# A change to a kernel

A Trainium2 kernel in Tile. Each change is traced through the code before it is run; then its result is given, and at the end why.

## The inputs

From the reference program:

~~~python
kernel_name = 'mk_recurrent_d2_jaxref_r8_d990b6'
~~~

The reference program's inputs, by name, type and shape:

~~~text
L0_attn_x: float32 [8, 1024, 128]
L0_attn_time_mix_k: float32 [1, 1, 128]
L0_attn_time_mix_v: float32 [1, 1, 128]
L0_attn_time_mix_r: float32 [1, 1, 128]
L0_attn_time_decay: float32 [16, 8]
L0_attn_time_first: float32 [16, 8]
L0_attn_Wk: float32 [128, 128]
L0_attn_Wv: float32 [128, 128]
L0_attn_Wr: float32 [128, 128]
L0_attn_Wo: float32 [128, 128]
L0_attn_ln_g: float32 [128]
L0_attn_ln_b: float32 [128]
L0_ffn_w_gate: float32 [352, 128]
L0_ffn_w_up: float32 [352, 128]
L0_ffn_w_down: float32 [128, 352]
L1_attn_Wq: float32 [1024, 128]
L1_attn_Wk: float32 [1024, 128]
L1_attn_Wv: float32 [1024, 128]
L1_attn_wq_conv: float32 [1024, 1, 4]
L1_attn_wk_conv: float32 [1024, 1, 4]
L1_attn_wv_conv: float32 [1024, 1, 4]
L1_attn_Wfa: float32 [128, 128]
L1_attn_Wfb: float32 [1024, 128]
L1_attn_Wb: float32 [8, 128]
L1_attn_Wga: float32 [128, 128]
L1_attn_Wgb: float32 [1024, 128]
L1_attn_A_log: float32 [8]
L1_attn_dt_bias: float32 [8, 128]
L1_attn_o_norm_w: float32 [128]
L1_attn_Wo: float32 [128, 1024]
L1_ffn_W1: float32 [4, 128, 512]
L1_ffn_b1: float32 [4, 512]
L1_ffn_W2: float32 [4, 512, 128]
L1_ffn_b2: float32 [4, 128]
L1_ffn_Wg: float32 [128, 4]
L1_ffn_bg: float32 [4]
~~~

## The kernel

This version passes the check below. Parts that the changes do not touch are left out, as marked.

~~~python
from contextlib import ExitStack
import concourse.bass as bass
import concourse.tile as tile
from concourse import mybir
from concourse._compat import with_exitstack
F32 = mybir.dt.float32
I32 = mybir.dt.int32
AF = mybir.ActivationFunctionType
ALU = mybir.AluOpType
AX = mybir.AxisListType
PSUM = bass.MemoryType.PSUM
DRAM = bass.MemoryType.DRAM
P = 128
NBP = 4
NC4 = 4
H = 8
LN_EPS = 1e-5
FI = 352
FCH = ((0, 128), (128, 128), (256, 96))
class K:
    def __init__(self, tc):
        self.tc = tc
        self.nc = tc.nc
    def t(self, pool, shape, tag, dt=F32):
        return pool.tile(shape, dt, name=tag, tag=tag)
def make_ident(nc, ident):
    nc.gpsimd.memset(ident, 0.0)
    nc.gpsimd.affine_select(out=ident, in_=ident, pattern=[[-1, P]], compare_op=ALU.not_equal,
                            fill=1.0, base=0, channel_multiplier=1)
def rsqrt(k, pool, v, n, tag):
    nc = k.nc
    y = k.t(pool, [P, n], tag + "_y")
    t = k.t(pool, [P, n], tag + "_nt")
    nc.vector.tensor_scalar(out=y.bitcast(I32), in0=v.bitcast(I32), scalar1=1, scalar2=None, op0=ALU.logical_shift_right)
    nc.vector.tensor_scalar(out=y.bitcast(I32), in0=y.bitcast(I32), scalar1=-1, scalar2=0x5F3759DF, op0=ALU.mult, op1=ALU.add)
    for _ in range(3):
        nc.gpsimd.tensor_tensor(out=t, in0=y, in1=y, op=ALU.mult)
        nc.gpsimd.tensor_tensor(out=t, in0=t, in1=v, op=ALU.mult)
        nc.gpsimd.tensor_scalar(out=t, in0=t, scalar1=-0.5, scalar2=1.5, op0=ALU.mult, op1=ALU.add)
        nc.gpsimd.tensor_tensor(out=y, in0=y, in1=t, op=ALU.mult)
    return y
# ... lines 42 to 60 left out
def load_weights(k, I, cst, c0, tmp, ps):
# ... lines 62 to 65 left out
    def w(name, shape, src=None, eng=None, pool=None):
        a = k.t(pool or cst, shape, name)
        (eng or nc.sync).dma_start(out=a, in_=src if src is not None else I[name])
        return a
# ... lines 70 to 78 left out
    dexp = k.t(c0, [P, 1], "dexp")
    nc.scalar.activation(out=dexp, in_=td, func=AF.Exp)
    nc.vector.tensor_copy(k.decay, dexp.to_broadcast([P, 256]))
    k.tf = w("tf", [P, 1], pool=c0)
# ... lines 83 to 110 left out
    for i, (o, n) in enumerate(FCH):
        pt = k.t(ps, [P, 512], "g")
        nc.tensor.transpose(pt[:n, :P], r[:, o:o + n], k.ident)
        nc.scalar.copy(k.wdq[:n, i, :], pt[:n, :P])
    k.cw = w("conv", [P, 2, H, 4])
    k.wfa = w("wfaT", [P, P])
    k.wfb = w("wfbT", [P, 1024])
# ... lines 118 to 120 left out
    k.negA = k.t(cst, [P, H], "negA")
    nc.scalar.activation(out=k.negA, in_=al, func=AF.Exp)
    nc.vector.tensor_scalar(out=k.negA, in0=k.negA, scalar1=-1.0, scalar2=None, op0=ALU.mult)
    k.dt = w("dt", [P, H])
# ... lines 125 to 129 left out
def value_weights(k, I, D, pool):
    nc = k.nc
    for i in range(4):
        wv = k.t(pool, [P, 256], "wv0")
        nc.sync.dma_start(out=wv, in_=I["wqkvT"][:, 2, 256 * i:256 * i + 256])
        cv = k.t(pool, [P, 4, 256], "cv0")
        nc.sync.dma_start(out=cv, in_=I["convv"][:, :, 256 * i:256 * i + 256].to_broadcast([P, 4, 256]))
        nc.vector.tensor_tensor(out=cv, in0=cv, in1=wv.unsqueeze(1).to_broadcast([P, 4, 256]), op=ALU.mult)
        nc.sync.dma_start(out=D["wv"][i], in_=cv)
def layer0(k, I, D, ctx):
    tc, nc = k.tc, k.nc
    wk = ctx.enter_context(tc.tile_pool(name="p1", bufs=2))
    st1 = ctx.enter_context(tc.tile_pool(name="p1s", bufs=2))
    ps = ctx.enter_context(tc.tile_pool(name="ps1", bufs=8, space=PSUM))
# ... lines 144 to 147 left out
    G = lambda: k.t(ps, [P, 512], "g")
    for bp in range(NBP):
        prev = None
        for c in range(NC4):
# ... lines 152 to 167 left out
            for i in range(3):
# ... lines 169 to 171 left out
                nc.tensor.matmul(q3, lhsT=k.w0b[:, i, :], rhs=xnT[:, :, 0:256], start=False, stop=True)
                pr.append(q)
            kk = k.t(wk, [P, 512], "k0")
            nc.scalar.copy(kk, pr[0])
# ... lines 176 to 188 left out
            for j in range(4):
                nc.tensor.transpose(po[:, P * j:P * j + P], o[:, P * j:P * j + P], k.ident)
            mv = stats(k, st1, [po[:, P * j:P * j + P] for j in range(4)], "lno")
            vo = k.t(st1, [P, 4], "vo")
            nc.vector.tensor_scalar(out=vo, in0=mv[:, :, 1], scalar1=LN_EPS, scalar2=None, op0=ALU.add)
# ... lines 194 to 208 left out
            for j in range(4):
                pg, pu = G(), G()
                nc.tensor.matmul(pg[:, :FI], lhsT=xqT[:, P * j:P * j + P], rhs=k.wgq[:, 0, :], start=True, stop=True)
                nc.tensor.matmul(pu[:, :FI], lhsT=xqT[:, P * j:P * j + P], rhs=k.wgq[:, 1, :], start=True, stop=True)
                nc.scalar.activation(out=h[:, j, :], in_=pg[:, :FI], func=AF.Silu)
                nc.vector.tensor_tensor(out=h[:, j, :], in0=h[:, j, :], in1=pu[:, :FI], op=ALU.mult)
            hv = h.rearrange("p j f -> p (j f)")
# ... lines 216 to 228 left out
            gg = k.t(wk, [P, 512], "g0")
            nc.scalar.activation(out=gg, in_=pd, func=AF.Silu)
            sv = s.rearrange("p j c -> p (j c)")
            nc.vector.tensor_mul(gg, gg, sv)
# ... lines 233 to 242 left out
            nc.sync.dma_start(out=D["xTp"][:, 2 * bp:2 * bp + 2, 3 + 256 * c:3 + 256 * c + 256], in_=xp)
def stats(k, pool, srcs, tag):
    nc = k.nc
    n = len(srcs)
    st = k.t(pool, [P, n, 6], tag + "_st")
    mv = k.t(pool, [P, n, 2], tag + "_mv")
    for j, s in enumerate(srcs):
        nc.vector.bn_stats(out=st[:, j, :], in_=s)
        nc.vector.bn_aggr(out=mv[:, j, :], in_=st[:, j, :])
    return mv
def layernorm(k, pool, wk, x, tag):
    nc = k.nc
    mv = stats(k, pool, [x[:, j, :] for j in range(4)], tag)
    v = k.t(pool, [P, 4], tag + "_v")
    nc.vector.tensor_scalar(out=v, in0=mv[:, :, 1], scalar1=LN_EPS, scalar2=None, op0=ALU.add)
    rs = rsqrt(k, pool, v, 4, tag)
    xn = k.t(wk, [P, 4, P], tag + "_xn")
    for j in range(4):
        nc.vector.tensor_scalar(out=xn[:, j, :], in0=x[:, j, :], scalar1=mv[:, j, 0:1], scalar2=rs[:, j:j + 1],
                                op0=ALU.subtract, op1=ALU.mult)
    return xn
def view(a, off, dims):
    return bass.AP(tensor=a.tensor, offset=a.offset + off, ap=[a.ap[0], *dims])
class Attn:
    def __init__(self, k, I, D, out, ctx):
        self.k, self.I, self.D, self.out = k, I, D, out
        tc, nc = k.tc, k.nc
        E = ctx.enter_context
        pool = lambda name, bufs, **kw: E(tc.tile_pool(name=name, bufs=bufs, **kw))
        self.sb = pool("sb", 1)
        self.pj = pool("pj", 1, space=PSUM)
        self.lv = pool("lv", 1, space=PSUM)
        self.ep = pool("ep", 1, space=PSUM)
        self.gp = pool("gp", 2, space=PSUM)
        self.st = pool("st", 2, space=PSUM)
        self.dr = pool("dr2", 2, space=DRAM)
        self.S = [self.t([P, H, P], "S%d" % b) for b in range(2)]
        self.vf = [self.t([P, 8, P], "vf%d" % i) for i in range(2)]
        self.af = [self.t([P, 8, P], "af%d" % i) for i in range(2)]
        self.vt = self.t([P, 8, 64], "vt")
        self.vb = self.t([P, 1024], "vb")
        self.U = self.t([P, 1024], "U")
        for a in self.vf + self.af + [self.vt, self.vb, self.U]:
            nc.gpsimd.memset(a, 0.0)
        nc.gpsimd.memset(self.vb[:, 0:1024:33], 1.0)
        self.nv = 0
        self.last = None
    def t(self, shape, tag, bufs=1):
        return self.sb.tile(shape, F32, name=tag, tag=tag, bufs=bufs)
    def G(self):
        return self.k.t(self.gp, [P, 512], "g")
    def E(self):
        return self.k.t(self.ep, [P, 512], "e")
    def Q(self):
        return self.k.t(self.st, [P, 512], "q")
    def tab(self, inst):
        if self.last is not None:
            self.k.tc.add_manual_dep(inst.ins, self.last.name,
                                     mybir.DependencyInfo(mybir.DependencyClass.NoSync, mybir.DependencyReason.DATA),
                                     reason="table order")
        self.last = inst.ins
    def run(self, batches):
        todo = [(n, i) for n in range(len(batches)) for i in range(4)]
        Bs = {}
        def batch(n):
            if n not in Bs:
                Bs[n] = self.prep(batches[n])
            return Bs[n]
        ahead = 5
        def do(f, p):
            if 0 <= p < len(todo):
                f(batch(todo[p][0]), todo[p][1])
        for p in range(-ahead - 2, len(todo)):
            do(self.gates, p)
            do(self.state, p)
            do(self.decays, p + ahead + 1)
            do(self.softplus, p + ahead + 2)
            do(self.levels, p + ahead)
            if p % 4 != 3:
                do(self.merge, p + 1)
            do(self.expert, p)
            do(self.output, p)
            if p % 4 == 3:
                do(self.merge, p + 1)
            do(self.keys, p + ahead + 1)
            do(self.values, p + 1)
    def prep(self, g):
        k, nc = self.k, self.k.nc
        bp, c = g // 4, g % 4
        B = {"g": g}
        xp = B["xp"] = self.t([P, 2, 260], "xp", 3)
        nc.sync.dma_start(out=xp, in_=self.D["xTp"][:, 2 * bp:2 * bp + 2, 256 * c:256 * c + 260])
        fa = B["fa"] = self.t([P, 512], "fa")
        pf = self.E()
        nc.tensor.matmul(pf.rearrange("p (b t) -> p b t", b=2), lhsT=k.wfa, rhs=xp[:, :, 4:260], start=True, stop=True)
        nc.scalar.copy(fa, pf)
        pb = self.E()
        for j in range(4):
            nc.tensor.matmul(pb[:, 8 * j:8 * j + 8], lhsT=self.tok(xp, j), rhs=k.wb, start=True, stop=True)
        be = B["beta"] = self.t([P, 4, H], "beta", 3)
        bv = be.rearrange("p j h -> p (j h)")
        self.tab(nc.scalar.activation(out=bv, in_=pb[:, :32], func=AF.Sigmoid))
        B["ssk"] = self.t([P, H, 4], "ssk", 3)
        B["ssq"] = self.t([P, H, 4], "ssq", 3)
        dt = lambda shape, tag: self.k.t(self.dr, shape, tag)
        B["dM"] = dt([4, 8, 4, 32, 162], "dM")
        B["dB"] = dt([4, P, 8, 96], "dB")
        B["dK"] = dt([4, P, 8, P], "dK")
        B["pairs"] = [{} for _ in range(4)]
        return B
    @staticmethod
    def tok(xp, j, shift=0):
        o = 3 - shift + P * (j % 2)
        return xp[:, j // 2, o:o + P]
    def keys(self, B, i):
        k, nc = self.k, self.k.nc
        V = nc.vector
        r = B["pairs"][i]
        F = r["F"] = self.t([P, 2, 2, 512], "F", 6)
        wd = r["wd"] = self.t([P, 2, 8], "wd", 3)
        w2 = self.t([P, 2, 256], "wqk")
        nc.sync.dma_start(out=w2, in_=self.I["wqkvT"][:, 0:2, 256 * i:256 * i + 256])
        for hl in range(2):
            h = 2 * i + hl
            for n in range(2):
                q = 1 - n
                pp = k.t(self.pj, [P, 2, 512], "pj")
                for b in range(2):
                    nc.tensor.matmul(pp[:, b, :259], lhsT=w2[:, q, P * hl:P * hl + P], rhs=B["xp"][:, b, 0:259], start=True, stop=True)
                yt = self.t([P, 512], "y", 3)
                y = yt.rearrange("p (b t) -> p b t", b=2)
                w = k.cw[:, q, h, :]
                nc.scalar.activation(out=y, in_=pp[:, :, 3:259], func=AF.Copy, scale=w[:, 3:4])
                for j in range(3):
                    V.scalar_tensor_tensor(out=y, in0=pp[:, :, j:j + 256], scalar=w[:, j:j + 1], in1=y, op0=ALU.mult, op1=ALU.add)
                self.tab(nc.scalar.activation(out=F[:, n, hl, :], in_=yt, func=AF.Silu))
        for hl in range(2):
            h = 2 * i + hl
            pp = k.t(self.pj, [P, 2, 512], "pj")
            pk, pq = pp[:, 0, :], pp[:, 1, :]
            for j in range(4):
                cs = slice(P * j, P * j + P)
                nc.tensor.transpose(pk[:, cs], F[:, 0, hl, cs], k.ident)
                nc.tensor.transpose(pq[:, cs], F[:, 1, hl, cs], k.ident)
            kn = self.t([P, 512], "y", 3)
            nc.scalar.copy(kn, pk)
            jk = self.t([P, P], "junk")
            jd = self.t([P, P], "junkd")
            for j in range(4):
                cs = slice(P * j, P * j + P)
                nc.scalar.activation(out=jk, in_=pk[:, cs], func=AF.Square, accum_out=B["ssk"][:, h, j:j + 1])
                nc.scalar.activation(out=jk, in_=pq[:, cs], func=AF.Square, accum_out=B["ssq"][:, h, j:j + 1])
                V.scalar_tensor_tensor(out=jd, in0=pq[:, cs], scalar=1.0, in1=kn[:, cs], op0=ALU.mult,
                                       op1=ALU.mult, accum_out=wd[:, 1, 4 * hl + j:4 * hl + j + 1])
        v = self.t([P, 8], "kv_v", 2)
        V.tensor_scalar(out=v, in0=B["ssk"][:, 2 * i:2 * i + 2, :].rearrange("p h j -> p (h j)"), scalar1=128e-6,
                        scalar2=None, op0=ALU.add)
        rv = self.t([P, 8], "kv_r", 2)
        V.reciprocal(rv, v)
        V.tensor_tensor(out=wd[:, 0].rearrange("p (h j) -> p h j", h=2), in0=rv.rearrange("p (h j) -> p h j", h=2),
                        in1=B["beta"][:, :, 2 * i:2 * i + 2].rearrange("p j h -> p h j"), op=ALU.mult)
        y = rsqrt(k, self.sb, v, 8, "kv")
        ik = r["ik"] = self.t([P, 8], "ik", 8)
        nc.gpsimd.tensor_tensor(out=ik, in0=y, in1=v, op=ALU.mult)
    def softplus(self, B, i):
        k, nc = self.k, self.k.nc
        V = nc.vector
        r = B["pairs"][i]
        RR = r["sp"] = self.t([P, 1024], "R")
        EE = self.t([P, 1024], "E")
        for hl in range(2):
            h = 2 * i + hl
            cs = slice(512 * hl, 512 * hl + 512)
            pz = self.E()
            nc.tensor.matmul(pz, lhsT=k.wfb[:, P * h:P * h + P], rhs=B["fa"], start=True, stop=True)
            dt = k.dt[:, h:h + 1]
            nc.scalar.activation(out=EE[:, cs], in_=pz, func=AF.Abs, bias=dt)
            nc.scalar.activation(out=RR[:, cs], in_=pz, func=AF.Relu, bias=dt)
        self.tab(nc.scalar.activation(out=EE, in_=EE, func=AF.Exp, scale=-1.0))
        for hl in range(2):
            cs = slice(512 * hl, 512 * hl + 512)
            L = self.t([P, 512], "L")
            self.tab(nc.scalar.activation(out=L, in_=EE[:, cs], func=AF.Ln, bias=1.0))
            V.tensor_add(RR[:, cs], RR[:, cs], L)
            L = self.t([P, 512], "L")
            V.tensor_scalar(out=L, in0=EE[:, cs], scalar1=1.0, scalar2=-1.0, op0=ALU.add, op1=ALU.add)
            V.tensor_sub(EE[:, cs], EE[:, cs], L)
        V.tensor_add(RR, RR, EE)
    def decays(self, B, i):
        k, nc = self.k, self.k.nc
        r = B["pairs"][i]
        a = r["a"] = self.t([P, 1024], "a", 2)
        for hl in range(2):
            h = 2 * i + hl
            cs = slice(512 * hl, 512 * hl + 512)
            self.tab(nc.scalar.activation(out=a[:, cs], in_=r["sp"][:, cs], func=AF.Exp, scale=k.negA[:, h:h + 1]))
    def levels(self, B, i):
        k, nc = self.k, self.k.nc
        V = nc.vector
        r = B["pairs"][i]
        F, tot = r["F"], r["a"]
        M = self.t([P, 8, 162], "M")
        nc.scalar.copy(M[:, :, 80:162:81], r["wd"].rearrange("p q u -> p u q"))
        KB = self.t([P, 1024], "KB")
        A = self.t([P, 8, 96], "A")
        V.tensor_tensor(out=KB, in0=F[:, 0].rearrange("p h t -> p (h t)"), in1=tot, op=ALU.mult)
        Fm = F.rearrange("p i h t -> p i (h t)")
        for l in range(7):
            hh = 1 << l
            if l % 2 == 0:
                la = k.t(self.lv, [P, 512], "lv")
            for u in range(8):
                o = la[:, 256 * (l % 2) + 32 * u:256 * (l % 2) + 32 * u + 32]
                if l < 5:
                    for qd in range(4):
                        cs = slice(P * u + 32 * qd, P * u + 32 * qd + 32)
                        rh = Fm[:, :, cs].rearrange("p i (n s t) -> p i n s t", s=2, t=hh)[:, :, :, 1, :]
                        nc.tensor.matmul(o[32 * qd:32 * qd + 32].rearrange("p (i n t) -> p i n t", i=2, t=hh),
                                         lhsT=KB[:, cs], rhs=rh, start=True, stop=True, tile_position=(0, 32 * qd))
                else:
                    if l == 6:
                        o = la[:, 64 * u:64 * u + 64]
                    for b in range(0, P, 2 * hh):
                        L = slice(P * u + b, P * u + b + hh)
                        R = slice(P * u + b + hh, P * u + b + 2 * hh)
                        nc.tensor.matmul(o[b:b + hh], lhsT=KB[:, L], rhs=Fm[:, 1, R], start=True, stop=True,
                                         tile_position=(0, b))
                        nc.tensor.matmul(o[b + hh:b + 2 * hh], lhsT=Fm[:, 0, R], rhs=KB[:, L], start=True, stop=True,
                                         tile_position=(0, b + hh))
            nb = 512 // hh
            tl, tr = tot[:, 0:2 * nb:2], tot[:, 1:2 * nb:2]
            Fr = Fm.rearrange("p i (n s t) -> p i n s t", s=2, t=hh)[:, :, :, 1, :]
            V.tensor_tensor(out=Fr, in0=Fr, in1=view(tl, 0, [[0, 2], [2, nb], [0, hh]]), op=ALU.mult)
            Kl = KB.rearrange("p (n s t) -> p n s t", s=2, t=hh)[:, :, 0, :]
            V.tensor_tensor(out=Kl, in0=Kl, in1=tr.unsqueeze(2).to_broadcast([P, nb, hh]), op=ALU.mult)
            nt = self.t([P, nb], "tot%d" % l, 8 if l == 6 else 1)
            V.tensor_tensor(out=nt, in0=tl, in1=tr, op=ALU.mult)
            tot = nt
            if l % 2 == 1:
                lv = la.rearrange("p (l u i e) -> p i l u e", l=2, u=8, i=2)
                for q in range(2):
                    o = 81 * q + 16 * (l - 1)
                    if l < 5:
                        nc.scalar.copy(M[:, :, o:o + 32].rearrange("p u (l e) -> p l u e", l=2), lv[:, q])
                    else:
                        nc.scalar.copy(M[:, :, o:o + 16], lv[:, q, 0])
            if l == 5:
                nc.scalar.copy(A[:, :, 0:32], la[:, 256:512].rearrange("p (u e) -> p u e", u=8))
            if l == 6:
                nc.scalar.copy(A[:, :, 32:96], la.rearrange("p (u e) -> p u e", u=8))
        r["gam"] = tot
        for qd in range(4):
            nc.sync.dma_start(out=B["dM"][i, :, qd].rearrange("u s e -> s u e"), in_=M[32 * qd:32 * qd + 32])
        nc.sync.dma_start(out=B["dB"][i], in_=A)
        kb = self.t([P, 8, P], "kbw")
        for hl in range(2):
            pk = k.t(self.lv, [P, 512], "lv")
            for j in range(4):
                nc.tensor.transpose(pk[:, P * j:P * j + P], KB[:, 512 * hl + P * j:512 * hl + P * j + P], k.ident)
            nc.scalar.copy(kb[:, 4 * hl:4 * hl + 4, :], pk.rearrange("p (u d) -> p u d", u=4))
        nc.sync.dma_start(out=B["dK"][i], in_=kb)
        if i == 3:
            self.solve(B)
    def solve(self, B):
        k, nc = self.k, self.k.nc
        V = nc.vector
        dM = B["dM"].rearrange("i u q s e -> (i u q) s e")
        U, vb = self.U, self.vb
        w = self.t([P, 32], "w")
        wn = self.t([P, 32], "wn")
        vb3 = vb.rearrange("p (a b) -> p a b", a=32)
        def fill(q):
            for half in range(2):
                pk = self.t([P, 16 * 81], "pk")
                nc.sync.dma_start(out=pk.rearrange("p (s e) -> p s e", s=16), in_=dM[:, 16 * half:16 * half + 16, 81 * q:81 * q + 81])
                o = 16 * half
                if q == 0:
                    nc.scalar.copy(w[:, o:o + 16], pk[:, 80:16 * 81:81])
                    nc.scalar.mul(wn[:, o:o + 16], w[:, o:o + 16], -1.0)
                else:
                    nc.scalar.copy(U[:, 33 * o:33 * o + 16 * 33 - 32:33], pk[:, 80:16 * 81:81])
                for l in range(5 - half):
                    hh = 1 << l
                    nb = max(8 // hh, 1)
                    src = view(pk, 16 * l + (8 if half else 0), [[2 * hh * 81 + hh, nb], [81, hh], [1, hh]])
                    dst = view(U, 33 * o + hh, [[2 * hh * 32 + 2 * hh, nb], [32, hh], [1, hh]])
                    if q == 0:
                        V.tensor_tensor(out=dst, in0=src, in1=view(wn, o, [[2 * hh, nb], [1, hh], [0, hh]]), op=ALU.mult)
                    else:
                        nc.scalar.copy(dst, src)
        fill(0)
        for t in range(1, 8):
            tmp = self.t([P, 1024], "tmp")
            tv = tmp[:, :4 * t * t].rearrange("p (z a b) -> p z a b", z=4, b=t)
            V.tensor_tensor(out=tv, in0=view(vb, 0, [[264, 4], [32, t], [1, t]]),
                            in1=view(U, t, [[264, 4], [0, t], [32, t]]), op=ALU.mult)
            V.tensor_reduce(out=view(vb, t, [[264, 4], [32, t]]), in_=tv, axis=AX.X, op=ALU.add)
        Z = self.t([P, 256], "Z")
        for n in (8, 16):
            hn = n // 2
            for z in range(32 // (2 * n)):
                o = z * 2 * n * 33
                for t0 in range(0, n, hn):
                    for i0 in range(0, n, min(n, 1024 // (hn * (t0 + hn)))):
                        ni = min(n, 1024 // (hn * (t0 + hn)))
                        nk = t0 + hn
                        tmp = self.t([P, 1024], "tmp")
                        tv = tmp[:, :ni * hn * nk].rearrange("p (i t k) -> p i t k", t=hn, k=nk)
                        V.tensor_tensor(out=tv, in0=view(U, o + n + 32 * i0, [[32, ni], [0, hn], [1, nk]]),
                                        in1=view(vb, o + 33 * n + t0, [[0, ni], [1, hn], [32, nk]]), op=ALU.mult)
                        V.tensor_reduce(out=view(Z, n * i0 + t0, [[n, ni], [1, hn]]), in_=tv, axis=AX.X, op=ALU.add)
                for i0 in range(0, n, hn):
                    nk = n - i0
                    nt = min(n, 1024 // (hn * nk))
                    for t0 in range(0, n, nt):
                        tmp = self.t([P, 1024], "tmp")
                        tv = tmp[:, :hn * nt * nk].rearrange("p (i t k) -> p i t k", t=nt, k=nk)
                        V.tensor_tensor(out=tv, in0=view(vb, o + 32 * i0 + i0, [[32, hn], [0, nt], [1, nk]]),
                                        in1=view(Z, n * i0 + t0, [[0, hn], [1, nt], [n, nk]]), op=ALU.mult)
                        V.tensor_reduce(out=view(vb, o + 32 * i0 + n + t0, [[32, hn], [1, nt]]), in_=tv, axis=AX.X, op=ALU.add)
        va = self.t([P, 1024], "tmp")
        V.tensor_tensor(out=va.rearrange("p (a b) -> p a b", a=32), in0=vb3, in1=w.unsqueeze(1).to_broadcast([P, 32, 32]), op=ALU.mult)
        vt = self.t([P, 16 * 81], "pk")[:, :1024]
        nc.scalar.copy(vt.rearrange("p (b a) -> p a b", a=32), va.rearrange("p (a b) -> p a b", a=32))
        fill(1)
        for nm, src in (("dV", va), ("dT", vt), ("dA", U)):
            B[nm] = k.t(self.dr, [4, 8, 4, 32, 32], nm)
            nc.sync.dma_start(out=B[nm].rearrange("i u q s t -> (i u q) (s t)"), in_=src)
    def merge(self, B, i):
        k, nc = self.k, self.k.nc
        r = B["pairs"][i]
        vf, af, vt = self.vf[self.nv % 2], self.af[self.nv % 2], self.vt
        self.nv += 1
        r["vf"], r["af"] = vf, af
        kb = r["kb"] = self.t([P, 8, P], "kb")
        nc.sync.dma_start(out=kb, in_=B["dK"][i])
        AK = self.t([P, 8, 96], "AK")
        nc.sync.dma_start(out=AK, in_=B["dB"][i])
        nc.sync.dma_start(out=af[0:64, :, 64:128], in_=B["dB"][i, 0:64, :, 32:96])
        for b in (0, 64):
            nc.sync.dma_start(out=af[b:b + 32, :, b + 32:b + 64], in_=B["dB"][i, b:b + 32, :, 0:32])
        for qd in range(4):
            rows = slice(32 * qd, 32 * qd + 32)
            nc.sync.dma_start(out=vf[rows, :, rows], in_=B["dV"][i, :, qd].rearrange("u s t -> s u t"))
            nc.sync.dma_start(out=af[rows, :, rows], in_=B["dA"][i, :, qd].rearrange("u s t -> s u t"))
            if qd < 3:
                cs = slice(32, 64) if qd == 1 else slice(0, 32)
                nc.sync.dma_start(out=vt[rows, :, cs], in_=B["dT"][i, :, qd].rearrange("u s t -> s u t"))
        fs = self.t([P, 8, 64], "fs")[:, :, 0:32]
        pf = self.G()
        for b in (0, 64):
            L, R = slice(b, b + 32), slice(b + 32, b + 64)
            for u in range(8):
                nc.tensor.matmul(pf[L, 32 * u:32 * u + 32], lhsT=AK[R, u, 0:32], rhs=vf[R, u, R], start=True, stop=True,
                                 tile_position=(b + 32, b))
            nc.scalar.mul(fs[L], pf[L, 0:256].rearrange("p (u t) -> p u t", u=8), -1.0)
        for b in (0, 64):
            L, R = slice(b, b + 32), slice(b + 32, b + 64)
            for u in range(8):
                nc.tensor.matmul(pf[L, 256 + 32 * u:288 + 32 * u], lhsT=vt[L, u, 0:32], rhs=fs[L, u, :], start=True, stop=True,
                                 tile_position=(b, b))
            nc.scalar.copy(vf[L, :, R], pf[L, 256:512].rearrange("p (u t) -> p u t", u=8))
        pt = self.G()
        L, R = slice(0, 32), slice(32, 64)
        for u in range(8):
            nc.tensor.matmul(pt[R, 32 * u:32 * u + 32], lhsT=fs[L, u, :], rhs=vt[L, u, 0:32], start=True, stop=True,
                             tile_position=(0, 32))
        nc.scalar.copy(vt[R, :, 0:32], pt[R, 0:256].rearrange("p (u t) -> p u t", u=8))
        L, R = slice(0, 64), slice(64, 128)
        f2 = self.t([P, 8, 64], "fs")
        pf = self.G()
        for u in range(8):
            nc.tensor.matmul(pf[L, 64 * u:64 * u + 64], lhsT=AK[R, u, 32:96], rhs=vf[R, u, R], start=True, stop=True,
                             tile_position=(64, 0))
        nc.scalar.mul(f2[L], pf[L].rearrange("p (u t) -> p u t", u=8), -1.0)
        pf = self.G()
        for u in range(8):
            nc.tensor.matmul(pf[L, 64 * u:64 * u + 64], lhsT=vt[L, u, :], rhs=f2[L, u, :], start=True, stop=True,
                             tile_position=(0, 0))
        nc.scalar.copy(vf[L, :, R], pf[L].rearrange("p (u t) -> p u t", u=8))
    def values(self, B, i):
        k, nc = self.k, self.k.nc
        wv = self.t([P, 4, 256], "wv")
        nc.sync.dma_start(out=wv, in_=self.D["wv"][i])
        vN = B["pairs"][i]["vN"] = self.t([P, 2, 2, 2, P], "vN", 2)
        for c in range(2):
            pv = self.E()
            for b in range(2):
                for j in range(4):
                    nc.tensor.matmul(pv[:, 256 * b:256 * b + 256], lhsT=self.tok(B["xp"], 2 * b + c, 3 - j), rhs=wv[:, j, :],
                                     start=(j == 0), stop=(j == 3))
            self.tab(nc.scalar.activation(out=vN[:, c].rearrange("p b h d -> p (b h d)"), in_=pv, func=AF.Silu))
    def state(self, B, i):
        k, nc = self.k, self.k.nc
        V = nc.vector
        r = B["pairs"][i]
        F, kb, vN, vf, af = r["F"], r["kb"], r["vN"], r["vf"], r["af"]
        if i == 0 and B["g"] % 4 == 0:
            for s in self.S:
                nc.gpsimd.memset(s, 0.0)
        so = r["so"] = self.t([P, 2, 2, 2], "so", 2)
        jk = self.t([P, P], "junk")
        Q = [(b, hl, slice(P * (2 * b + hl), P * (2 * b + hl) + P)) for b in range(2) for hl in range(2)]
        for c in range(2):
            cols = lambda q, hl, b: F[:, q, hl, P * (2 * b + c):P * (2 * b + c) + P]
            pr = self.Q()
            for b, hl, cs in Q:
                nc.tensor.matmul(pr[:, cs], lhsT=cols(0, hl, b), rhs=self.S[b][:, 2 * i + hl, :], start=True, stop=True)
            rr = self.t([P, 512], "rr")
            for b, hl, cs in Q:
                u = 4 * hl + 2 * b + c
                V.scalar_tensor_tensor(out=rr[:, cs], in0=vN[:, c, b, hl, :], scalar=r["ik"][:, u:u + 1], in1=pr[:, cs],
                                       op0=ALU.mult, op1=ALU.subtract)
            pu = self.Q()
            for b, hl, cs in Q:
                nc.tensor.matmul(pu[:, cs], lhsT=vf[:, 4 * hl + 2 * b + c, :], rhs=rr[:, cs], start=True, stop=True)
            u = self.t([P, 512], "u")
            nc.scalar.copy(u, pu)
            pq = self.Q()
            for b, hl, cs in Q:
                nc.tensor.matmul(pq[:, cs], lhsT=cols(1, hl, b), rhs=self.S[b][:, 2 * i + hl, :], start=True, stop=False)
                nc.tensor.matmul(pq[:, cs], lhsT=af[:, 4 * hl + 2 * b + c, :], rhs=u[:, cs], start=False, stop=True)
            pS = self.Q()
            for b, hl, cs in Q:
                nc.tensor.matmul(pS[:, cs], lhsT=kb[:, 4 * hl + 2 * b + c, :], rhs=u[:, cs], start=True, stop=True)
            for b, hl, cs in Q:
                S = self.S[b][:, 2 * i + hl, :]
                n = 4 * hl + 2 * b + c
                V.scalar_tensor_tensor(out=S, in0=S, scalar=r["gam"][:, n:n + 1], in1=pS[:, cs], op0=ALU.mult, op1=ALU.add)
            nc.scalar.copy(vN[:, c].rearrange("p b h d -> p (b h d)"), pq)
            for b, hl, cs in Q:
                nc.scalar.activation(out=jk, in_=vN[:, c, b, hl, :], func=AF.Square, accum_out=so[:, hl, b, c:c + 1])
    def gates(self, B, i):
        k, nc = self.k, self.k.nc
        if i == 0:
            ga = B["ga"] = self.t([P, 512], "ga")
            pg = self.G()
            nc.tensor.matmul(pg.rearrange("p (b t) -> p b t", b=2), lhsT=k.wga, rhs=B["xp"][:, :, 3:259], start=True, stop=True)
            nc.scalar.copy(ga, pg)
        wgb = self.t([P, 256], "wgb")
        nc.sync.dma_start(out=wgb, in_=self.I["wgbT"][:, 256 * i:256 * i + 256])
        B["pairs"][i]["sg"] = []
        for c in range(2):
            pg = self.G()
            for b in range(2):
                nc.tensor.matmul(pg[:, 256 * b:256 * b + 256], lhsT=B["ga"][:, P * (2 * b + c):P * (2 * b + c) + P], rhs=wgb,
                                 start=True, stop=True)
            sg = self.t([P, 512], "sg", 2)
            self.tab(nc.scalar.activation(out=sg, in_=pg, func=AF.Sigmoid))
            B["pairs"][i]["sg"].append(sg)
    def output(self, B, i):
        k, nc = self.k, self.k.nc
        V = nc.vector
        r = B["pairs"][i]
        o, so = r["vN"], r["so"]
        if i == 0:
            B["s1"] = self.t([P, 512], "s1")
        wo = self.t([P, 2, P], "wo")
        nc.sync.dma_start(out=wo, in_=self.I["wo1T"][:, 2 * i:2 * i + 2, :])
        nc.gpsimd.tensor_scalar(out=wo, in0=wo, scalar1=k.onw[:, 0:1], scalar2=None, op0=ALU.mult)
        v = self.t([P, 8], "ov", 2)
        nc.gpsimd.tensor_scalar(out=v, in0=B["ssq"][:, 2 * i:2 * i + 2, :].rearrange("p h j -> p (h j)"), scalar1=128e-5 * P,
                                scalar2=16384e-11 * P, op0=ALU.mult, op1=ALU.add)
        nc.gpsimd.tensor_tensor(out=v, in0=v, in1=so.rearrange("p h b c -> p (h b c)"), op=ALU.add)
        nc.gpsimd.tensor_scalar(out=v, in0=v, scalar1=1.0 / P, scalar2=None, op0=ALU.mult)
        y = rsqrt(k, self.sb, v, 8, "oy")
        pw = self.G()
        for c in range(2):
            sg = r["sg"][c]
            pt = self.G()
            for b in range(2):
                for hl in range(2):
                    cs = slice(P * (2 * b + hl), P * (2 * b + hl) + P)
                    n = 4 * hl + 2 * b + c
                    V.scalar_tensor_tensor(out=sg[:, cs], in0=o[:, c, b, hl, :], scalar=y[:, n:n + 1], in1=sg[:, cs],
                                           op0=ALU.mult, op1=ALU.mult)
                    nc.tensor.transpose(pt[:, cs], sg[:, cs], k.ident)
            oT = self.t([P, 512], "oT")
            nc.scalar.copy(oT, pt)
            for b in range(2):
                j = 2 * b + c
                for hl in range(2):
                    nc.tensor.matmul(pw[:, P * j:P * j + P], lhsT=oT[:, P * (2 * b + hl):P * (2 * b + hl) + P], rhs=wo[:, hl, :],
                                     start=(hl == 0), stop=(hl == 1))
        if i == 0:
            nc.scalar.copy(B["s1"], pw)
        else:
            V.tensor_tensor(out=B["s1"], in0=B["s1"], in1=pw, op=ALU.add)
        if i == 3:
            self.combine(B)
    def route(self, B):
        k, nc = self.k, self.k.nc
        V = nc.vector
        xp = B["xp"]
        pl = self.E()
        for j in range(4):
            nc.tensor.matmul(pl[:, 4 * j:4 * j + 4], lhsT=self.tok(xp, j), rhs=k.wg, start=True, stop=True)
        lg = self.t([P, 4, 4], "lg")
        V.tensor_tensor(out=lg, in0=pl[:, 0:16].rearrange("p (j e) -> p j e", j=4),
                        in1=k.bg.unsqueeze(1).to_broadcast([P, 4, 4]), op=ALU.add)
        mx = self.t([P, 4], "mx")
        V.tensor_reduce(out=mx, in_=lg, axis=AX.X, op=ALU.max)
        oh = B["oh"] = self.t([P, 4, 4], "oh")
        V.tensor_tensor(out=oh, in0=lg, in1=mx.unsqueeze(2).to_broadcast([P, 4, 4]), op=ALU.is_equal)
        free = self.t([P, 4], "free")
        V.tensor_scalar(out=free, in0=oh[:, :, 0], scalar1=-1.0, scalar2=1.0, op0=ALU.mult, op1=ALU.add)
        for e in range(1, 4):
            V.tensor_tensor(out=oh[:, :, e], in0=oh[:, :, e], in1=free, op=ALU.mult)
            if e < 3:
                V.tensor_tensor(out=free, in0=free, in1=oh[:, :, e], op=ALU.subtract)
        acc = B["acc"] = self.t([P, 512], "acc")
        po = self.E()
        ohT = self.t([P, 512], "w2")[:4]
# ... lines 756 to 762 left out
    def expert(self, B, e):
        k, nc = self.k, self.k.nc
        V = nc.vector
# ... lines 766 to 772 left out
        for b in range(2):
            hT = []
            for f in range(4):
                ph = self.E()
                nc.tensor.matmul(ph[:, :256], lhsT=w1[:, P * f:P * f + P], rhs=xp[:, b, 3:259], start=True, stop=True)
                hf = self.t([P, 256], "hf", 4)
                self.tab(nc.scalar.activation(out=hf, in_=ph[:, :256], func=AF.Gelu, bias=k.b1[:, e, f:f + 1]))
                hT.append(hf)
            py = self.E()
            for j in range(2):
# ... lines 783 to 789 left out
    def combine(self, B):
        nc = self.k.nc
        V = nc.vector
        acc = B["acc"]
        self.tab(nc.scalar.activation(out=acc, in_=acc, func=AF.Silu))
        x2 = self.t([P, 512], "w1")
        nc.sync.dma_start(out=x2, in_=self.D["x2"][B["g"]].rearrange("p j c -> p (j c)"))
# ... lines 797 to 803 left out
def tile_recurrent_d2(ctx, tc, I, out, debug=None):
    k = K(tc)
    E = ctx.enter_context
    cst = E(tc.tile_pool(name="cst", bufs=1))
    dr = E(tc.tile_pool(name="dr", bufs=1, space=DRAM))
    D = {"x2": k.t(dr, [16, P, 4, P], "dx2"), "wv": k.t(dr, [4, P, 4, 256], "dwv"), "xTp": k.t(dr, [P, 8, 1028], "dxTp")}
    with ExitStack() as c1:
        c0 = c1.enter_context(tc.tile_pool(name="c0", bufs=1))
        with tc.tile_pool(name="tmp", bufs=2) as tmp, tc.tile_pool(name="ps0", bufs=2, space=PSUM) as ps:
# ... lines 813 to 818 left out
_OUTS = [((8, 1024, 128), "float32")]
def lay(inputs):
# ... lines 821 to 832 left out
    d["wqkvT"] = c(np.stack([g["L1_attn_W" + n].T for n in "qkv"], 1))
    d["conv"] = c(np.stack([g["L1_attn_w%s_conv" % n].reshape(8, 128, 4).transpose(1, 0, 2) for n in "qk"], 1))
    d["convv"] = c(g["L1_attn_wv_conv"].reshape(1024, 4).T).reshape(1, 4, 1024)
    d["wfaT"], d["wfbT"], d["wbT"] = c(g["L1_attn_Wfa"].T), c(g["L1_attn_Wfb"].T), c(g["L1_attn_Wb"].T)
# ... lines 837 to 845 left out
def kernel(**inputs):
# ... lines 847 to 850 left out
    for name, a in lay(inputs).items():
        arrays[f"in_{name}_dram"] = a
        I[name] = nc.dram_tensor(f"in_{name}_dram", a.shape, mybir.dt.from_np(a.dtype), kind="ExternalInput").ap()
    shape, dtype = _OUTS[0]
    out = nc.dram_tensor("out_0_dram", shape, F32, kind="ExternalOutput").ap()
# ... lines 856 to 860 left out
~~~

## The check

Each version is built for the chip and then run in the instruction-level simulator with its race detector on. The run must end, and the outputs must be finite and agree with the reference within bounds. A version can fail by a data race, a semaphore race, a deadlock, NaN or inf, wrong values, a read of memory that it has not written, or a refusal by the build. The simulator fills memory that was never written with NaN and refuses most reads of bytes that still belong to an earlier tile. Tile gives a tile its slot at its first write; tiles of one tag take their slots in the order in which the code first writes them, while other ready work may be reordered; a deadlock over slots is found when the kernel is built.

## Change 1, to the kernel above

~~~diff
--- before.py
+++ after.py
@@ -313,19 +313,25 @@
             if 0 <= p < len(todo):
                 f(batch(todo[p][0]), todo[p][1])
         for p in range(-ahead - 2, len(todo)):
-            do(self.gates, p)
+            do(self.silu, p + ahead)
+            do(self.values_act, p)
+            do(self.gates_act, p)
+            do(self.decays, p + ahead)
+            do(self.softplus, p + ahead + 1)
             do(self.state, p)
-            do(self.decays, p + ahead + 1)
-            do(self.softplus, p + ahead + 2)
             do(self.levels, p + ahead)
+            do(self.stats, p + ahead)
+            do(self.ship, p + ahead)
             if p % 4 != 3:
                 do(self.merge, p + 1)
             do(self.expert, p)
             do(self.output, p)
             if p % 4 == 3:
                 do(self.merge, p + 1)
-            do(self.keys, p + ahead + 1)
+            do(self.conv, p + ahead + 1)
             do(self.values, p + 1)
+            do(self.gates, p + 1)
+            do(self.rates, p + ahead + 2)
     def prep(self, g):
         k, nc = self.k, self.k.nc
         bp, c = g // 4, g % 4
@@ -354,28 +360,37 @@
     def tok(xp, j, shift=0):
         o = 3 - shift + P * (j % 2)
         return xp[:, j // 2, o:o + P]
-    def keys(self, B, i):
-        k, nc = self.k, self.k.nc
-        V = nc.vector
-        r = B["pairs"][i]
-        F = r["F"] = self.t([P, 2, 2, 512], "F", 6)
-        wd = r["wd"] = self.t([P, 2, 8], "wd", 3)
+    def conv(self, B, i):
+        k, nc = self.k, self.k.nc
+        V = nc.vector
+        r = B["pairs"][i]
         w2 = self.t([P, 2, 256], "wqk")
         nc.sync.dma_start(out=w2, in_=self.I["wqkvT"][:, 0:2, 256 * i:256 * i + 256])
+        r["y"] = []
         for hl in range(2):
-            h = 2 * i + hl
             for n in range(2):
                 q = 1 - n
                 pp = k.t(self.pj, [P, 2, 512], "pj")
                 for b in range(2):
                     nc.tensor.matmul(pp[:, b, :259], lhsT=w2[:, q, P * hl:P * hl + P], rhs=B["xp"][:, b, 0:259], start=True, stop=True)
-                yt = self.t([P, 512], "y", 3)
+                yt = self.t([P, 512], "y", 4)
                 y = yt.rearrange("p (b t) -> p b t", b=2)
-                w = k.cw[:, q, h, :]
+                w = k.cw[:, q, 2 * i + hl, :]
                 nc.scalar.activation(out=y, in_=pp[:, :, 3:259], func=AF.Copy, scale=w[:, 3:4])
                 for j in range(3):
                     V.scalar_tensor_tensor(out=y, in0=pp[:, :, j:j + 256], scalar=w[:, j:j + 1], in1=y, op0=ALU.mult, op1=ALU.add)
-                self.tab(nc.scalar.activation(out=F[:, n, hl, :], in_=yt, func=AF.Silu))
+                r["y"].append(yt)
+    def silu(self, B, i):
+        r = B["pairs"][i]
+        F = r["F"] = self.t([P, 2, 2, 512], "F", 6)
+        for hl in range(2):
+            for n in range(2):
+                self.tab(self.k.nc.scalar.activation(out=F[:, n, hl, :], in_=r["y"][2 * hl + n], func=AF.Silu))
+    def stats(self, B, i):
+        k, nc = self.k, self.k.nc
+        V = nc.vector
+        r = B["pairs"][i]
+        F, wd = r["F"], r["wd"]
         for hl in range(2):
             h = 2 * i + hl
             pp = k.t(self.pj, [P, 2, 512], "pj")
@@ -384,7 +399,7 @@
                 cs = slice(P * j, P * j + P)
                 nc.tensor.transpose(pk[:, cs], F[:, 0, hl, cs], k.ident)
                 nc.tensor.transpose(pq[:, cs], F[:, 1, hl, cs], k.ident)
-            kn = self.t([P, 512], "y", 3)
+            kn = self.t([P, 512], "L")
             nc.scalar.copy(kn, pk)
             jk = self.t([P, P], "junk")
             jd = self.t([P, P], "junkd")
@@ -404,12 +419,11 @@
         y = rsqrt(k, self.sb, v, 8, "kv")
         ik = r["ik"] = self.t([P, 8], "ik", 8)
         nc.gpsimd.tensor_tensor(out=ik, in0=y, in1=v, op=ALU.mult)
-    def softplus(self, B, i):
-        k, nc = self.k, self.k.nc
-        V = nc.vector
+    def rates(self, B, i):
+        k, nc = self.k, self.k.nc
         r = B["pairs"][i]
         RR = r["sp"] = self.t([P, 1024], "R")
-        EE = self.t([P, 1024], "E")
+        EE = r["E"] = self.t([P, 1024], "E")
         for hl in range(2):
             h = 2 * i + hl
             cs = slice(512 * hl, 512 * hl + 512)
@@ -418,6 +432,11 @@
             dt = k.dt[:, h:h + 1]
             nc.scalar.activation(out=EE[:, cs], in_=pz, func=AF.Abs, bias=dt)
             nc.scalar.activation(out=RR[:, cs], in_=pz, func=AF.Relu, bias=dt)
+    def softplus(self, B, i):
+        k, nc = self.k, self.k.nc
+        V = nc.vector
+        r = B["pairs"][i]
+        RR, EE = r["sp"], r["E"]
         self.tab(nc.scalar.activation(out=EE, in_=EE, func=AF.Exp, scale=-1.0))
         for hl in range(2):
             cs = slice(512 * hl, 512 * hl + 512)
@@ -442,7 +461,7 @@
         r = B["pairs"][i]
         F, tot = r["F"], r["a"]
         M = self.t([P, 8, 162], "M")
-        nc.scalar.copy(M[:, :, 80:162:81], r["wd"].rearrange("p q u -> p u q"))
+        r["wd"] = self.t([P, 2, 8], "wd", 3)
         KB = self.t([P, 1024], "KB")
         A = self.t([P, 8, 96], "A")
         V.tensor_tensor(out=KB, in0=F[:, 0].rearrange("p h t -> p (h t)"), in1=tot, op=ALU.mult)
@@ -491,8 +510,7 @@
             if l == 6:
                 nc.scalar.copy(A[:, :, 32:96], la.rearrange("p (u e) -> p u e", u=8))
         r["gam"] = tot
-        for qd in range(4):
-            nc.sync.dma_start(out=B["dM"][i, :, qd].rearrange("u s e -> s u e"), in_=M[32 * qd:32 * qd + 32])
+        r["M"] = M
         nc.sync.dma_start(out=B["dB"][i], in_=A)
         kb = self.t([P, 8, P], "kbw")
         for hl in range(2):
@@ -501,6 +519,12 @@
                 nc.tensor.transpose(pk[:, P * j:P * j + P], KB[:, 512 * hl + P * j:512 * hl + P * j + P], k.ident)
             nc.scalar.copy(kb[:, 4 * hl:4 * hl + 4, :], pk.rearrange("p (u d) -> p u d", u=4))
         nc.sync.dma_start(out=B["dK"][i], in_=kb)
+    def ship(self, B, i):
+        nc = self.k.nc
+        M = B["pairs"][i]["M"]
+        nc.scalar.copy(M[:, :, 80:162:81], B["pairs"][i]["wd"].rearrange("p q u -> p u q"))
+        for qd in range(4):
+            nc.sync.dma_start(out=B["dM"][i, :, qd].rearrange("u s e -> s u e"), in_=M[32 * qd:32 * qd + 32])
         if i == 3:
             self.solve(B)
     def solve(self, B):
@@ -624,14 +648,18 @@
         k, nc = self.k, self.k.nc
         wv = self.t([P, 4, 256], "wv")
         nc.sync.dma_start(out=wv, in_=self.D["wv"][i])
-        vN = B["pairs"][i]["vN"] = self.t([P, 2, 2, 2, P], "vN", 2)
+        pp = B["pairs"][i]["pv"] = k.t(self.pj, [P, 2, 512], "pj")
         for c in range(2):
-            pv = self.E()
+            pv = pp[:, c, :]
             for b in range(2):
                 for j in range(4):
                     nc.tensor.matmul(pv[:, 256 * b:256 * b + 256], lhsT=self.tok(B["xp"], 2 * b + c, 3 - j), rhs=wv[:, j, :],
                                      start=(j == 0), stop=(j == 3))
-            self.tab(nc.scalar.activation(out=vN[:, c].rearrange("p b h d -> p (b h d)"), in_=pv, func=AF.Silu))
+    def values_act(self, B, i):
+        r = B["pairs"][i]
+        vN = r["vN"] = self.t([P, 2, 2, 2, P], "vN", 2)
+        for c in range(2):
+            self.tab(self.k.nc.scalar.activation(out=vN[:, c].rearrange("p b h d -> p (b h d)"), in_=r["pv"][:, c, :], func=AF.Silu))
     def state(self, B, i):
         k, nc = self.k, self.k.nc
         V = nc.vector
@@ -681,15 +709,20 @@
             nc.scalar.copy(ga, pg)
         wgb = self.t([P, 256], "wgb")
         nc.sync.dma_start(out=wgb, in_=self.I["wgbT"][:, 256 * i:256 * i + 256])
-        B["pairs"][i]["sg"] = []
+        B["pairs"][i]["pg"] = []
         for c in range(2):
             pg = self.G()
             for b in range(2):
                 nc.tensor.matmul(pg[:, 256 * b:256 * b + 256], lhsT=B["ga"][:, P * (2 * b + c):P * (2 * b + c) + P], rhs=wgb,
                                  start=True, stop=True)
+            B["pairs"][i]["pg"].append(pg)
+    def gates_act(self, B, i):
+        r = B["pairs"][i]
+        r["sg"] = []
+        for pg in r["pg"]:
             sg = self.t([P, 512], "sg", 2)
-            self.tab(nc.scalar.activation(out=sg, in_=pg, func=AF.Sigmoid))
-            B["pairs"][i]["sg"].append(sg)
+            self.tab(self.k.nc.scalar.activation(out=sg, in_=pg, func=AF.Sigmoid))
+            r["sg"].append(sg)
     def output(self, B, i):
         k, nc = self.k, self.k.nc
         V = nc.vector
~~~

### Trace

1. The diff, in order.
- `run`: new order `silu(p+5)`, `values_act(p)`, `gates_act(p)`, `decays(p+5)`, `softplus(p+6)`, `state(p)`, `levels(p+5)`, `stats`, `ship`, `merge`, `expert`, `output`, `conv(p+6)`, `values(p+1)`, `gates(p+1)`, `rates(p+7)`.
- `keys` splits into `conv` (tags `wqk`, `pj`, `y`, now 4 slots), `silu` (`F`, 6 slots) and `stats` (`pj`, `L` for `kn`).
- `softplus` splits: `rates` writes `R` and `E`, `softplus` finishes them.
- `levels` makes the `wd` handle. `ship` copies `wd` into `M`, stores `M` and calls `solve`.
- `values` writes one two-bank `pj` tile and `values_act` writes `vN`.
- `gates` writes two `g` tiles and `gates_act` writes `sg`.

2. Names at the first trips. p=-7 runs only `rates(0)`. Its `batch(0)` calls `prep` first, so `fa`, `xp` and `beta` exist. p=-6 runs `softplus(0)`, which reads `r["sp"]` and `r["E"]`, then `conv(0)`, then `rates(1)`. p=-5 runs `silu(0)` on `r["y"]`, `decays(0)`, `levels(0)`, `stats(0)` and `ship(0)`. `levels` sets `r["wd"]` before `stats` reads the name. At p=-1 `values(0)` and `gates(0)` run, and at p=0 their act halves precede `state(0)`. At p=63 the calls with an index above 63 are skipped, and the act halves for 63 find tiles made at p=62. Every name has its writer first. The method `stats` does not shadow the module function, because `layernorm` calls the global one.

3. `y`: `conv(p+6)` writes four tiles, appended in order (hl, n), and `silu` indexes `2 * hl + n`. The next conv comes after `silu(p+6)` in iteration p+1, so four slots hold exactly four tiles. `kn` has moved away from this tag; with `y` still used there it might have collided, but `kn = self.t([P, 512], "L")` closes that. The earlier `L` tiles of `softplus(p+6)` have all their readers before `stats(p+5)`.

4. `wd` is only a handle in `levels`. Its first writes are in `stats`: `wd[:, 1, ...]` through `accum_out` for all eight columns and `wd[:, 0]` by the multiply. `ship` reads it after both. For `M`, the levels copies fill columns 0 to 79 and 81 to 160, and `M[:, :, 80:162:81]` fills 80 and 161. All 162 columns are written before the DMAs. `M` of the next pair is first written after `ship`, and `solve` runs after the fourth store.

5. `pj`, one slot of two banks. Order: four conv tiles in iteration p, then the `values(p+1)` tile, read by `values_act(p+1)` early in iteration p+1, then two tiles in `stats`. Does anything take `pj` between the values matmuls and their readers? `gates`, `rates`, `prep` and `silu` use `g`, `e` or none. The reader `in_=r["pv"][:, c, :]` therefore frees it in code order. Each bank has two column groups, and group b=0 finishes its four matmuls before b=1 opens with `start`. The skill page on PSUM says a first matmul clears bits and not data, so the finished sums stay.

6. `g`, two slots. At i=0 `gates` takes one tile for `ga`, copied out, then two held tiles. Nothing asks for a `g` tile before `gates_act` in the next iteration; `merge` and `output` come later there. `sg` has two slots, whose old readers in `output(p)` lie before `gates_act(p+1)`. Banks: 2+1+1+2+2 = 8, unchanged.

7. `R` has one slot. At the end of iteration p, `rates(p+7)` has `RR = r["sp"] = self.t([P, 1024], "R")` and writes it with Relu. The holder is R(p+6). `softplus(p+6)` has read it, but `decays(p+6)` stands in iteration p+1, later in the code. At p=-6 this is R(1) against `decays(0)`. Two tiles are wanted in code order and one slot exists. Does this make a cycle?

8. The waits: Relu(p+7) waits for both Exp activations of `decays(p+6)`. Those need the finished `softplus(p+6)`, an `a` slot (two, and a(p+4) is done), and the table chain before them: `silu(p+6)`, `values_act(p+1)`, `gates_act(p+1)`. The Silu inputs come from `conv(p+6)`, the others from `values(p+1)` and `gates(p+1)`. None reads R(p+7) or E(p+7). Relu and Abs are not passed through `self.tab`, so the chain does not place them ahead of `decays`. Ready work may be moved ahead of the Relu.

9. A second path might go through PSUM `e`, one slot. `pz` of `rates(p+7)`, hl=0, stays held until its Relu, and hl=1 waits behind it. Do the predecessors of `decays(p+6)` need a later `e` tile? `expert(p)` and its `e` tiles precede `rates(p+7)`. `prep`, when p+7 is a multiple of four, takes its two `e` tiles before `pz`. `expert(p+1)` comes after `decays(p+6)`. At the batch change `prep` needs `fa` free of `rates(p+6)`, whose Relu waits on `decays(p+5)`, earlier in the chain than that `prep`. No loop closes.

10. Then `softplus(p+7)` stands after `decays(p+6)` in the chain, so its need for R(p+7) agrees with the slot order. `E` is clean: `softplus(p+6)` reads E(p+6) before `rates(p+7)`. Both decay reads precede the slot's release, so the Relu cannot overwrite the old R: the release depends on all accessors.

11. `F`: F(p+6) is first written in iteration p+1 and F(p) was last read by `state(p)`, so six slots suffice. The two `vN` slots and three `wd` slots are ample. `xp`: batch n is prepared at p=4n-7 and batch n-3 ended at p=4n-9, so three slots hold. `dK` and `dB` of batch n are first written at p=4n-5, after the last merge of batch n-2 at p=4n-6.

12. Space: `y` grows by 2048 bytes per partition. The printed `sb` tags come to roughly 197 KiB, but `cst` and parts of `expert` and `route` are left out, so the total cannot be formed. This stays open. No new operand form arises: the PSUM reads are by ScalarE and VectorE only, and GpSimd still gets SBUF operands.

13. Weighing: the riskiest new access is the Relu into the single `R` slot before `decays(p+6)` in code order. It is carried by `self.tab(nc.scalar.activation(out=a[:, cs], in_=r["sp"][:, cs], ...))`, whose predecessors never need R(p+7). The forecast is a pass. Next in likelihood are a slot deadlock at build on `R` and lack of SBUF space.

Verdict before the run: it passes the check (chance of passing: 66 in 100).

### Result

The version produced NaN or inf.

~~~text
NonfiniteError: tmp_6136 has 9 nonfinite elements, 0.03587372448979592%
~~~

## Trying a fix

The message gives 9 nonfinite elements as 0.03587372448979592% of `tmp_6136`, hence 25088 = 128 * 196 elements. That matches `tmp[:, :4 * t * t]` at t=7 in `solve`, so the triangular inverse blows up. Its factor `w` comes from `wd[:, 0]`, which is beta / (ssk + 128e-6). The change puts `do(self.stats, p + ahead)` after `do(self.levels, p + ahead)`, but `levels` multiplies `F` in place through `out=Fr`. `stats` then sums squares of decayed keys: `ssk` is too small and `w` too large; `ssq`, `wd[:, 1]` and `ik` are wrong too. A repair must have `stats` read `F` as it was before that scaling. Swapping the calls needs no copy of `F`; the `wd` tile must then be made in `stats`.

~~~diff
--- before.py
+++ after.py
@@ -320,6 +320,6 @@
             do(self.softplus, p + ahead + 1)
             do(self.state, p)
+            do(self.stats, p + ahead)
             do(self.levels, p + ahead)
-            do(self.stats, p + ahead)
             do(self.ship, p + ahead)
             if p % 4 != 3:
@@ -391,5 +391,6 @@
         V = nc.vector
         r = B["pairs"][i]
-        F, wd = r["F"], r["wd"]
+        F = r["F"]
+        wd = r["wd"] = self.t([P, 2, 8], "wd", 3)
         for hl in range(2):
             h = 2 * i + hl
@@ -462,5 +463,4 @@
         F, tot = r["F"], r["a"]
         M = self.t([P, 8, 162], "M")
-        r["wd"] = self.t([P, 2, 8], "wd", 3)
         KB = self.t([P, 1024], "KB")
         A = self.t([P, 8, 96], "A")
~~~

`stats` now reads `F` straight from `silu`, and the in-place multiply in `levels` waits for those reads. `pj` is free after `values_act`, `L` after `softplus`, and neither needs `levels(p+5)`, so no slot cycle appears. `wd` keeps three slots and is written before `ship`. No tile grows, and the failing version already built. The remaining risk is a second numerical or ordering fault hidden behind the blow-up. Chance of passing: 90 in 100.

The patched version passed the check.

The pass confirms that norms taken before `levels` end the blow-up, and that slots and space still fit; the patched version was not run on a chip. No run tested the `wd` hunks alone. The patch cures the fault. It gives up the place of `stats` behind `levels`: the first scaling of `F` now waits for the reads in `stats`. Alternatively, `stats` could stay behind `levels` and read an unscaled copy of `F`, at a cost in space.

## Why change 1 failed

The rule is plain data flow in the code: Tile's tracking keeps conflicting accesses to a tile in the order that the program writes, and in the failing version a read of `F` was written behind a write that changes its value. Before the change, `keys` took the norms right after its Silu had filled `F`, one iteration ahead of `levels` for that pair. A chip executing the failing order would compute from the same wrong norms.

The trace in hindsight. Step 2 is true of the names but stopped short. It accepted `levels(0)`, `stats(0)`, `ship(0)` because "`levels` sets `r["wd"]` before `stats` reads the name", and so checked that each name existed but not what value it held. Step 4 repeated this for `wd`: it confirmed that the writers of `wd` precede `ship`, without asking what `stats` reads. Step 11 treated `F` as a slot count only, with its write in `silu` and its last read in `state`. It missed the writer between them, `V.tensor_tensor(out=Fr, in0=Fr, ...)`, where `Fr` is a view of `Fm`, itself a view of `F`.

In the original kernel `keys(p + ahead + 1)` stood near the end of iteration p, with only `values(p + 1)` after it, while `levels` took that pair in iteration p+1. Comparing that order with the new one would have shown the swap before the run. The slot worries in steps 7 to 10 did not surface as a build deadlock, and the patched version keeps the same `R` order. The space left open in step 12 sufficed, since the build went through.

To carry over. When a stage is split and its parts are reordered, list every in-place write to each shared tile, views included, and check that each read still gets the value it needs, whether the read or the write was moved.
